# A change to a kernel

A Trainium2 kernel in Tile for eight cores. Each change is traced through the code before it is run; then its result is given, and at the end why.

## The inputs

From the reference program:

~~~python
kernel_name = 'mk_xattn_ffn_d1_seqx_r4_635667'
~~~

The reference program's inputs, by name, type and shape, before any split over the cores:

~~~text
x: bfloat16 [2, 1024, 256]
ctx_1024: bfloat16 [2, 64, 256]
L0_xattn_Wq: bfloat16 [256, 256]
L0_xattn_bq: bfloat16 [256]
L0_xattn_Wk: bfloat16 [256, 256]
L0_xattn_bk: bfloat16 [256]
L0_xattn_Wv: bfloat16 [256, 256]
L0_xattn_bv: bfloat16 [256]
L0_ffn_Wq: bfloat16 [256, 512]
L0_ffn_Wkv: bfloat16 [256, 1024]
L0_ffn_Ws: bfloat16 [256, 8]
L0_ffn_Wo: bfloat16 [8, 64, 256]
L0_ffn_bo: bfloat16 [8, 256]
~~~

## The kernel

This version passes the check below.

~~~python
import numpy as np
import concourse.bass as bass
from concourse import mybir
from concourse.libnrt import PhysicalAddress
from concourse.masks import make_identity
from concourse.replica_groups import (
    get_dma_mask_from_physical,
    logical_to_physical_core_id,
)
AF = mybir.ActivationFunctionType
ALU = mybir.AluOpType
AX = mybir.AxisListType
BF = mybir.dt.bfloat16
F32 = mybir.dt.float32
POOL = mybir.EngineType.Pool
SP = mybir.EngineType.SP
EPS = 1e-5
CHIP = [list(range(8))]
PAIRS = 4
KV = 512 + 520
def input_shard_spec():
    return {
        "x": ("core_a", ("core_b", "hbm"), None),
        "ctx_1024": ("core_a", None, None),
    }
def _place(arm):
    rank = arm.logical % 8
    base = arm.logical - rank
    return rank, [logical_to_physical_core_id(base + q, arm.node_id_4) for q in range(8)]
class _InOrder:
    def __init__(self, tc, engine):
        self._tc, self._engine = tc, engine
    def __getattr__(self, name):
        call = getattr(self._engine, name)
        return lambda *a, **k: self._tc.keep_in_program_order(call(*a, **k))
def kernel(tc, ins, outs):
    nc = tc.nc
    pe, act, dve, pool = (_InOrder(tc, e) for e in (nc.tensor, nc.scalar, nc.vector, nc.gpsimd))
    out = outs[0]
    with (
        tc.sbuf_pool(name="const", bufs=1) as cp,
        tc.sbuf_pool(name="pt", bufs=3) as ptp,
        tc.psum_pool(name="ps", bufs=1) as pp,
    ):
        def sb(shape, name, dt=BF):
            return cp.tile(shape, dt, name=name)
        ctx = sb([64, 256], "ctx")
        x_sb = sb([128, 2, 256], "x_sb")
        wq = sb([128, 2, 256], "wq")
        wk = sb([128, 2, 256], "wk")
        wv = sb([128, 2, 256], "wv")
        bq = sb([128, 2], "bq")
        bv = sb([1, 256], "bv")
        wqf = sb([128, 2, 512], "wqf")
        wkvf = sb([128, 2, 1024], "wkvf")
        ws = sb([128, 2, 8], "ws")
        wo = sb([128, 4, 256], "wo")
        bo = sb([8, 256], "bo")
        for dst, src in (
            (wk, ins["L0_xattn_Wk"][:, :].rearrange("(k p) c -> p k c", p=128)),
            (ctx, ins["ctx_1024"][0]),
            (wq, ins["L0_xattn_Wq"][:, :].rearrange("(k p) c -> p k c", p=128)),
            (x_sb, ins["x"][0].rearrange("(p j) c -> p j c", j=2)),
            (wv, ins["L0_xattn_Wv"][:, :].rearrange("(k p) c -> p k c", p=128)),
            (bq, ins["L0_xattn_bq"][:].rearrange("(k p) -> p k", p=128)),
            (bv, ins["L0_xattn_bv"][:].unsqueeze(0)),
            (wkvf, ins["L0_ffn_Wkv"][:, :].rearrange("(k p) d -> p k d", p=128)),
            (wqf, ins["L0_ffn_Wq"][:, :].rearrange("(k p) d -> p k d", p=128)),
            (ws, ins["L0_ffn_Ws"][:, :].rearrange("(k p) h -> p k h", p=128)),
            (wo, ins["L0_ffn_Wo"][:, :, :].flatten().rearrange("(g p e) -> p g e", p=128, e=256)),
            (bo, ins["L0_ffn_bo"][:, :]),
        ):
            nc.sync.dma_start(out=dst[:], in_=src)
        nhalf = sb([128, 1], "nhalf", F32)
        dve.memset(nhalf[:], -0.5)
        warm = sb([128, 1], "warm")
        act.activation(warm[:], nhalf[:], AF.Exp)
        ones = sb([1, 64], "ones")
        dve.memset(ones[:], 1.0)
        ident = sb([128, 128], "ident")
        make_identity(nc, ident[:])
        qz = [sb([128, PAIRS, 2, 128], f"qz{j}") for j in range(2)]
        for j in range(2):
            dve.memset(qz[j][:], 0.0)
        kvo = [sb([128, KV], f"kvo{j}") for j in range(2)]
        kvr = [sb([128, 3, KV], f"kvr{j}") for j in range(2)]
        for j in range(2):
            pool.memset(kvo[j][:, 512:].rearrange("p (b e) -> p b e", e=65)[:, :, 64:65], 1.0)
        every = [sb([128, 8, 256], f"every{j}") for j in range(2)]
        identf = sb([128, 128], "identf", F32)
        pool.tensor_copy(identf[:], ident[:])
        def ps_s(shape, name, dt=F32):
            return pp.tile(shape, dt, name=name, tag="s", bufs=2)
        def ps_a(i, shape, name, dt=F32):
            return pp.tile(shape, dt, name=name, tag=f"a{i}")
        def ptr(out_ap, in_ap, n=128):
            pe.transpose(out_ap, in_ap, ident[:n, :n])
        wkT_ps = ps_a(0, [128, 2, 256], "wkT_ps", BF)
        for c in range(2):
            for k in range(2):
                ptr(wkT_ps[:, c, k * 128:(k + 1) * 128], wk[:, k, c * 128:(c + 1) * 128])
        ctxT_ps = ps_a(1, [128, 2, 64], "ctxT_ps", BF)
        for c in range(2):
            ptr(ctxT_ps[:, c], ctx[:, c * 128:(c + 1) * 128], 64)
        wkT = sb([128, 2, 256], "wkT")
        act.copy(wkT[:, 0], wkT_ps[:, 0])
        dve.tensor_copy(wkT[:, 1], wkT_ps[:, 1])
        ctxT = sb([128, 2, 64], "ctxT")
        dve.tensor_copy(ctxT[:], ctxT_ps[:])
        wqm = sb([128, 2], "wqm", F32)
        wqmb = sb([128, 2, 2], "wqmb")
        junk = sb([128, 256], "junk")
        for k in range(2):
            act.activation(junk[:], wq[:, k], AF.Copy, scale=-1.0 / 256, accum_out=wqm[:, k:k + 1])
        dve.tensor_copy(wqmb[:, 0], wqm[:])
        dve.tensor_tensor(wqmb[:, 1], wqm[:], wqmb[:, 0], op=ALU.subtract)
        kc_ps = ps_a(3, [128, 2, 64], "kc_ps")
        for m in range(2):
            for k in range(2):
                pe.matmul(kc_ps[:, m], wkT[:, k, m * 128:(m + 1) * 128], ctxT[:, k], start=(k == 0), stop=(k == 1))
        kc = sb([128, 2, 2, 64], "kc")
        dve.tensor_copy(kc[:, 0], kc_ps[:])
        dve.tensor_tensor(kc[:, 1], kc_ps[:], kc[:, 0], op=ALU.subtract)
        xT_ps = ps_a(2, [128, 2, 256], "xT_ps", BF)
        for j in range(2):
            for c in range(2):
                ptr(xT_ps[:, c, j * 128:(j + 1) * 128], x_sb[:, j, c * 128:(c + 1) * 128])
        xT = sb([128, 2, 256], "xT")
        act.copy(xT[:], xT_ps[:])
        st = [sb([128, 6], f"st{i}", F32) for i in range(4)]
        mv = [sb([128, 2], f"mv{i}", F32) for i in range(4)]
        rs = [sb([128, 1], f"rs{i}", F32) for i in range(4)]
        def layernorm_stats(i, src):
            dve.bn_stats(st[i][:], src)
            dve.bn_aggr(mv[i][:], st[i][:])
            dve.tensor_scalar(rs[i][:], mv[i][:, 1:2], EPS, None, op0=ALU.add)
            pool.tensor_tensor(rs[i][:], rs[i][:], nhalf[:], op=ALU.pow)
        for j in range(2):
            layernorm_stats(j, x_sb[:, j])
        m_ps = ps_a(0, [128, 2, 64], "m_ps")
        for m in range(2):
            for half in range(2):
                for k in range(2):
                    pe.matmul(m_ps[:, m], wq[:, k, m * 128:(m + 1) * 128], kc[:, half, k], start=(half + k == 0), stop=False)
            for a, b in ((0, 0), (1, 0), (0, 1)):
                for k in range(2):
                    pe.matmul(m_ps[:, m], wqmb[:, a, k:k + 1].to_broadcast([128, 128]), kc[:, b, k], start=False, stop=(b + k == 2))
        bqk_ps = ps_a(1, [128, 64], "bqk_ps")
        for half in range(2):
            for k in range(2):
                pe.matmul(bqk_ps[:], bq[:, k:k + 1].to_broadcast([128, 128]), kc[:, half, k], start=(half + k == 0), stop=(half + k == 2))
        m_sb = sb([128, 2, 2, 64], "m_sb")
        dve.tensor_copy(m_sb[:, 0], m_ps[:])
        dve.tensor_tensor(m_sb[:, 1], m_ps[:], m_sb[:, 0], op=ALU.subtract)
        bqk = sb([128, 64], "bqk", F32)
        act.copy(bqk[:], bqk_ps[:])
        wvT_ps = ps_s([128, 2, 256], "wvT_ps", BF)
        for k in range(2):
            for c in range(2):
                ptr(wvT_ps[:, c, k * 128:(k + 1) * 128], wv[:, k, c * 128:(c + 1) * 128])
        wvT = sb([128, 2, 256], "wvT")
        act.copy(wvT[:], wvT_ps[:])
        t1 = sb([128, 2, 64], "t1", F32)
        nmax = sb([128, 2], "nmax", F32)
        pc = sb([128, 2, 64], "pc")
        pcs = sb([128, 2], "pcs", F32)
        pcr = sb([128, 2], "pcr", F32)
        pcT = sb([64, 2, 128], "pcT")
        x1 = sb([128, 2, 256], "x1", F32)
        h2 = sb([128, 2, 256], "h2")
        h2T = [sb([128, 2, 128], f"h2T{j}") for j in range(2)]
        mu2 = [mv[2 + j][:, 0:1] for j in range(2)]
        for j in range(2):
            sc_ps = ps_a(2 + j, [128, 64], f"sc_ps{j}")
            for half in range(2):
                for k in range(2):
                    pe.matmul(sc_ps[:], xT[:, k, j * 128:(j + 1) * 128], m_sb[:, half, k], start=(half + k == 0), stop=(half + k == 2))
            dve.scalar_tensor_tensor(t1[:, j], sc_ps[:], rs[j][:], bqk[:], op0=ALU.mult, op1=ALU.add)
            dve.tensor_reduce(nmax[:, j:j + 1], t1[:, j], axis=AX.X, op=ALU.max, negate=True)
            act.activation(pc[:, j], t1[:, j], AF.Exp, bias=nmax[:, j:j + 1], accum_out=pcs[:, j:j + 1])
        vc_ps = ps_s([64, 256], "vc_ps")
        for k in range(2):
            pe.matmul(vc_ps[:], ctxT[:, k], wvT[:, k], start=(k == 0), stop=False)
        pe.matmul(vc_ps[:], ones[:], bv[:], start=False, stop=True)
        vc = sb([64, 2, 256], "vc")
        act.copy(vc[:, 0], vc_ps[:])
        dve.tensor_tensor(vc[:, 1], vc_ps[:], vc[:, 0], op=ALU.subtract)
        av_ps = [None, None]
        for j in range(2):
            pcT_ps = ps_a(j, [64, 128], f"pcT_ps{j}", BF)
            ptr(pcT_ps[:], pc[:, j])
            dve.tensor_copy(pcT[:, j], pcT_ps[:])
            dve.reciprocal(pcr[:, j:j + 1], pcs[:, j:j + 1])
            av_ps[j] = ps_a(2 + j, [128, 256], f"av_ps{j}")
            for half in range(2):
                pe.matmul(av_ps[j][:], pcT[:, j], vc[:, half], start=(half == 0), stop=(half == 1))
        for j in range(2):
            dve.scalar_tensor_tensor(x1[:, j], av_ps[j][:], pcr[:, j:j + 1], x_sb[:, j], op0=ALU.mult, op1=ALU.add)
            layernorm_stats(2 + j, x1[:, j])
        def normalize(j):
            dve.tensor_scalar(h2[:, j], x1[:, j], mu2[j], rs[2 + j][:], op0=ALU.subtract, op1=ALU.mult)
            h2T_ps = ps_a(j, [128, 2, 128], f"h2T_ps{j}", BF)
            for c in range(2):
                ptr(h2T_ps[:, c], h2[:, j, c * 128:(c + 1) * 128])
            act.copy(h2T[j][:], h2T_ps[:])
        def project_k(j):
            k_ps = ps_a(2 + j, [128, PAIRS, 128], f"k_ps{j}")
            for p in range(PAIRS):
                for k in range(2):
                    pe.matmul(k_ps[:, p], wkvf[:, k, p * 128:(p + 1) * 128], h2T[j][:, k], start=(k == 0), stop=(k == 1))
            (dve.tensor_copy if j else act.copy)(kvo[j][:, 0:512].rearrange("p (g n) -> p g n", g=PAIRS), k_ps[:])
        def project_v(j):
            v_ps = ps_a(j, [128, 512], f"v_ps{j}")
            for k in range(2):
                pe.matmul(v_ps[:], h2T[j][:, k], wkvf[:, k, 512:1024], start=(k == 0), stop=(k == 1))
            dve.tensor_copy(kvo[j][:, 512:].rearrange("p (b e) -> p b e", e=65)[:, :, 0:64], v_ps[:].rearrange("p (b e) -> p b e", e=64))
        def project_q(j):
            q_ps = ps_a(2, [128, PAIRS, 128], "q_ps1") if j else ps_s([128, PAIRS, 128], "q_ps0")
            for p in range(PAIRS):
                for k in range(2):
                    pe.matmul(q_ps[:, p], wqf[:, k, p * 128:(p + 1) * 128], h2T[j][:, k], start=(k == 0), stop=(k == 1))
            act.copy(qz[j][0:64, :, 0], q_ps[0:64])
            dve.tensor_copy(qz[j][64:128, :, 1], q_ps[64:128])
        normalize(0)
        project_k(0)
        normalize(1)
        project_v(0)
        project_q(0)
        project_k(1)
        project_v(1)
        project_q(1)
        with tc.collective(replica_groups=CHIP, shared_outs=[t[:] for t in kvr], sems=2) as cc:
            for arm in tc.SwitchCoreId([POOL], n=256):
                r, phys = _place(arm)
                first = r - r % 4
                mask = 0xFFFF
                for q in range(first, first + 4):
                    mask &= get_dma_mask_from_physical(phys[r], phys[q])
                for j in range(2):
                    dsts = [
                        bass.Dst(
                            kvr[j][:, (r - q) % 4 - 1, :],
                            rid=arm.pa.rid,
                            pnc=PhysicalAddress.from_phys(phys[q]).pnc,
                            write_sem=cc.sems[j].sem,
                        )
                        for q in range(first, first + 4)
                        if q != r
                    ]
                    assert mask == 0xFFFF
                    cc.remote_dma_fused([bass.RemoteDMATransfer(dma_engine_mask=mask, srcs=[kvo[j][:]], dsts=dsts)])
            for j in range(2):
                cc.wait_inc(cc.sems[j], 48, acquire=[kvr[j][:]])
        units = []
        def unit(p, src, j):
            units.append((p, src, j))
        for t, j in ((0, 0), (1, 0), (0, 1), (1, 1)):
            for p in range(PAIRS):
                unit(p, kvo[t][:], j)
        for t in range(2):
            for x in range(3):
                for p in range(PAIRS):
                    unit(p, kvr[t][:, x], 0)
        for p in range(PAIRS):
            for t in range(2):
                for x in range(3):
                    unit(p, kvr[t][:, x], 1)
        last = {(u[0], u[2]): i for i, u in enumerate(units)}
        groups = [range(i, i + 4) for i in range(0, len(units), 4)]
        s_of, e_of = {}, {}
        def scores(i):
            s = s_of[i] = ps_s([128, 4, 2, 128], "s")
            for n, u in enumerate(groups[i]):
                p, src, j = units[u]
                pe.matmul(s[:, n], src[:, p * 128:(p + 1) * 128], qz[j][:, p], start=True, stop=True)
        def exps(i):
            e = e_of[i] = ptp.tile([128, 4, 2, 128], BF, name="e")
            act.activation(e[:], s_of.pop(i)[:], AF.Exp, scale=0.125)
        acc = [None] * 3
        opened = set()
        def acc_of(p, j):
            return acc[j][:, p] if p < 3 else acc[2][:, j]
        def values(i):
            e = e_of.pop(i)
            for n, u in enumerate(groups[i]):
                p, src, j = units[u]
                va = src[:, 512 + p * 130:512 + (p + 1) * 130].rearrange("p (h e) -> p h e", h=2)
                bank = j if p < 3 else 2
                for h in range(2):
                    pe.matmul(acc_of(p, j)[:, h], e[:, n, h], va[:, h], start=bank not in opened, stop=(u == last[p, j]), skip_group_check=True)
                    opened.add(bank)
        hs = sb([128, 2, 8], "hs", F32)
        hsT = sb([8, 2, 128], "hsT")
        h2f = sb([128, 2, 256], "h2f", F32)
        h2fT = sb([128, 2, 2, 128], "h2fT", F32)
        wsf = sb([128, 2, 8], "wsf", F32)
        sg = sb([128, 2, 8], "sg", F32)
        def head_1():
            pool.tensor_copy(wsf[:], ws[:])
            for j in range(2):
                dve.tensor_scalar(h2f[:, j], x1[:, j], mu2[j], rs[2 + j][:], op0=ALU.subtract, op1=ALU.mult)
        def head_2():
            h2fT_ps = ps_a(3, [128, 2, 2, 128], "h2fT_ps", F32)
            for j in range(2):
                for c in range(2):
                    pe.transpose(h2fT_ps[:, j, c], h2f[:, j, c * 128:(c + 1) * 128], identf[:])
            dve.tensor_copy(h2fT[:], h2fT_ps[:])
        def head_3():
            z_ps = ps_a(3, [128, 2, 8], "z_ps")
            for j in range(2):
                for k in range(2):
                    pe.matmul(z_ps[:, j], h2fT[:, j, k], wsf[:, k], start=(k == 0), stop=(k == 1))
            z = sb([128, 2, 8], "z", F32)
            dve.tensor_copy(z[:], z_ps[:])
            return z
        def head_4(z):
            ez = sb([128, 2, 8], "ez", F32)
            act.activation(ez[:], z[:], AF.Exp, scale=-1.0)
            dve.tensor_scalar(ez[:], ez[:], 1.0, None, op0=ALU.add)
            dve.reciprocal(sg[:], ez[:])
            top = sb([128, 2, 8], "top", F32)
            rest = sb([128, 2, 8], "rest", F32)
            hsb = sb([128, 2, 8], "hsb")
            for j in range(2):
                dve.max(top[:, j], sg[:, j])
            dve.memset(top[:, :, 3:8], 2.0)
            for j in range(2):
                dve.match_replace(out=rest[:, j], in_to_replace=top[:, j], in_values=sg[:, j], imm_value=-1.0)
            dve.scalar_tensor_tensor(hs[:], rest[:], 0.0, sg[:], op0=ALU.is_lt, op1=ALU.mult)
            dve.tensor_copy(hsb[:], hs[:])
            return hsb
        def head_5(hsb):
            hsT_ps = ps_a(3, [8, 2, 128], "hsT_ps", BF)
            for j in range(2):
                ptr(hsT_ps[:, j], hsb[:, j])
            dve.tensor_copy(hsT[:], hsT_ps[:])
        o2 = {(j, p): sb([128, 2, 64], f"o2{j}{p}") for j in range(2) for p in range(PAIRS)}
        o2T = {(j, p): sb([128, 128], f"o2T{j}{p}") for j in range(2) for p in range(PAIRS)}
        y = [sb([128, 256], f"y{j}") for j in range(2)]
        def weigh(j, p):
            a = acc_of(p, j)
            w = sb([128, 2], f"w{j}{p}", F32)
            dve.reciprocal(w[:], a[:, :, 64])
            dve.tensor_tensor(w[:], w[:], hs[:, j, 2 * p:2 * p + 2], op=ALU.mult)
            dve.tensor_tensor(o2[j, p][:], a[:, :, 0:64], w[:].unsqueeze(2).to_broadcast([128, 2, 64]), op=ALU.mult)
        def turn(j, p):
            o2T_ps = ps_a(3, [128, 128], f"o2T_ps{j}{p}", BF)
            ptr(o2T_ps[:], o2[j, p][:].rearrange("p h e -> p (h e)"))
            dve.tensor_copy(o2T[j, p][:], o2T_ps[:])
        y_ps = [None, None]
        def open_y(j):
            y_ps[j] = ps_a(0, [128, 256], f"y_ps{j}") if j else ps_a(3, [128, 256], f"y_ps{j}")
            pe.matmul(y_ps[j][:], hsT[:, j], bo[:], start=True, stop=False, skip_group_check=True)
        def project(j, p):
            pe.matmul(y_ps[j][:], o2T[j, p][:], wo[:, p], start=False, stop=(p == PAIRS - 1), skip_group_check=True)
        def send(j):
            dve.tensor_tensor(y[j][:], y_ps[j][:], x1[:, j], op=ALU.add)
            rows = out[:, :, :].flatten().rearrange("(r p j f) -> j p r f", r=8, p=128, j=2)[j]
            with tc.collective(replica_groups=CHIP, shared_outs=[every[j][:]], sems=1, stream=f"rows{j}") as cc:
                for arm in tc.SwitchCoreId([POOL, SP], n=256):
                    r, phys = _place(arm)
                    if r:
                        cc.remote_dma_fused([
                            bass.RemoteDMATransfer(
                                dma_engine_mask=get_dma_mask_from_physical(phys[r], phys[0]),
                                srcs=[y[j][:]],
                                dsts=[bass.Dst(every[j][:, r, :], rid=arm.pa.rid, pnc=PhysicalAddress.from_phys(phys[0]).pnc, write_sem=cc.sems[0].sem)],
                            )
                        ])
                    else:
                        nc.sync.dma_start(out=rows[:, 0], in_=y[j][:])
                        cc.wait_entry_barrier(synchronizes=[every[j][:]])
                        cc.wait_inc(cc.sems[0], 3 * 16 + 4 * 8, acquire=[every[j][:]])
                        nc.sync.dma_start(out=rows[:, 1:8], in_=every[j][:, 1:8])
        z, hsb = [], []
        side = {
            1: [head_1],
            2: [head_2],
            3: [lambda: z.append(head_3())],
            4: [lambda: hsb.append(head_4(z[0]))],
            6: [lambda: head_5(hsb[0])],
            9: [lambda: [weigh(0, p) for p in range(PAIRS)]],
            10: [lambda: [turn(0, p) for p in range(2)]],
            11: [lambda: [turn(0, p) for p in range(2, PAIRS)], lambda: open_y(1), lambda: weigh(1, 0)],
            12: [lambda: open_y(0), lambda: [project(0, p) for p in range(PAIRS)], lambda: send(0), lambda: weigh(1, 1)],
            13: [lambda: turn(1, 0), lambda: turn(1, 1)],
            14: [lambda: project(1, 0), lambda: project(1, 1), lambda: weigh(1, 2), lambda: turn(1, 2)],
        }
        scores(0)
        exps(0)
        scores(1)
        n = len(groups)
        for j in range(2):
            acc[j] = ps_a(2 * j, [128, 3, 2, 65], f"acc{j}")
        acc[2] = ps_a(1, [128, 2, 2, 65], "acc2")
        for i in range(n):
            if i:
                exps(i)
            if i + 2 < n:
                scores(i + 2)
            values(i)
            for f in side.get(i, ()):
                f()
        project(1, 2)
        weigh(1, 3)
        turn(1, 3)
        project(1, 3)
        send(1)
~~~

## The check

Each version is built for the chip and then run in the instruction-level simulator with its race detector on. The run must end, and the outputs must be finite and agree with the reference within bounds. A version can fail by a data race, a semaphore race, a deadlock, NaN or inf, wrong values, a read of memory that it has not written, or a refusal by the build. The simulator fills memory that was never written with NaN and refuses most reads of bytes that still belong to an earlier tile. Tile gives a tile its slot at its first write; tiles of one tag take their slots in the order in which the code first writes them, while other ready work may be reordered; a deadlock over slots is found when the kernel is built. The race detector takes semaphore waits and drains, with what follows from them, as order. Queue order serves between TensorE's matmuls and transposes, except in the row-tile case below; on another engine it does not order a compute instruction's write after an earlier compute instruction's read, whatever the distance. It also counts as data races, when nothing orders them, two engines on one PSUM bank and 32-partition quadrant, reads included; two matmuls from different row tiles of one tiling mode into one bank and quadrant; and two Pool instructions in which different Q7 cores both read or both write the same 16 partitions, the cores being counted from each operand's start partition. A wait on an engine's compute instruction covers its earlier compute instructions. Most reads of SBUF or PSUM bytes last written under another tensor's name are refused, padding included.

## Change 1, to the kernel above

~~~diff
--- before.py
+++ after.py
@@ -75,7 +75,7 @@
         dve.memset(nhalf[:], -0.5)
         warm = sb([128, 1], "warm")
         act.activation(warm[:], nhalf[:], AF.Exp)
-        ones = sb([1, 64], "ones")
+        ones = sb([128, 128], "ones")
         dve.memset(ones[:], 1.0)
         ident = sb([128, 128], "ident")
         make_identity(nc, ident[:])
@@ -95,48 +95,61 @@
             return pp.tile(shape, dt, name=name, tag=f"a{i}")
         def ptr(out_ap, in_ap, n=128):
             pe.transpose(out_ap, in_ap, ident[:n, :n])
-        wkT_ps = ps_a(0, [128, 2, 256], "wkT_ps", BF)
+        def keep_warm(dump, n):
+            for _ in range(n):
+                pe.matmul(dump, ones[:], ones[:], start=True, stop=True, skip_group_check=True)
+        kc_ps = ps_a(3, [128, 512], "kc_ps")
+        keep_warm(kc_ps[:, 384:512], 18)
+        wkT = sb([128, 2, 256], "wkT")
+        wkT_ps = [ps_a(c, [128, 256], f"wkT_ps{c}", BF) for c in range(2)]
         for c in range(2):
             for k in range(2):
-                ptr(wkT_ps[:, c, k * 128:(k + 1) * 128], wk[:, k, c * 128:(c + 1) * 128])
-        ctxT_ps = ps_a(1, [128, 2, 64], "ctxT_ps", BF)
+                ptr(wkT_ps[c][:, k * 128:(k + 1) * 128], wk[:, k, c * 128:(c + 1) * 128])
+        ctxT_ps = ps_a(2, [128, 2, 64], "ctxT_ps", BF)
         for c in range(2):
             ptr(ctxT_ps[:, c], ctx[:, c * 128:(c + 1) * 128], 64)
-        wkT = sb([128, 2, 256], "wkT")
-        act.copy(wkT[:, 0], wkT_ps[:, 0])
-        dve.tensor_copy(wkT[:, 1], wkT_ps[:, 1])
+        act.copy(wkT[:, 0], wkT_ps[0][:])
+        dve.tensor_copy(wkT[:, 1], wkT_ps[1][:])
         ctxT = sb([128, 2, 64], "ctxT")
         dve.tensor_copy(ctxT[:], ctxT_ps[:])
+        keep_warm(kc_ps[:, 384:512], 4)
         wqm = sb([128, 2], "wqm", F32)
         wqmb = sb([128, 2, 2], "wqmb")
         junk = sb([128, 256], "junk")
         for k in range(2):
             act.activation(junk[:], wq[:, k], AF.Copy, scale=-1.0 / 256, accum_out=wqm[:, k:k + 1])
+        kcv = kc_ps[:, 0:128].rearrange("p (m s) -> p m s", m=2)
+        for m in range(2):
+            for k in range(2):
+                pe.matmul(kcv[:, m], wkT[:, k, m * 128:(m + 1) * 128], ctxT[:, k], start=(k == 0), stop=(k == 1))
+        kc = sb([128, 2, 2, 64], "kc")
+        dve.tensor_copy(kc[:, 0], kcv)
+        dve.tensor_tensor(kc[:, 1], kcv, kc[:, 0], op=ALU.subtract)
         dve.tensor_copy(wqmb[:, 0], wqm[:])
         dve.tensor_tensor(wqmb[:, 1], wqm[:], wqmb[:, 0], op=ALU.subtract)
-        kc_ps = ps_a(3, [128, 2, 64], "kc_ps")
-        for m in range(2):
-            for k in range(2):
-                pe.matmul(kc_ps[:, m], wkT[:, k, m * 128:(m + 1) * 128], ctxT[:, k], start=(k == 0), stop=(k == 1))
-        kc = sb([128, 2, 2, 64], "kc")
-        dve.tensor_copy(kc[:, 0], kc_ps[:])
-        dve.tensor_tensor(kc[:, 1], kc_ps[:], kc[:, 0], op=ALU.subtract)
-        xT_ps = ps_a(2, [128, 2, 256], "xT_ps", BF)
+        xT_ps = ps_s([128, 2, 256], "xT_ps", BF)
         for j in range(2):
             for c in range(2):
                 ptr(xT_ps[:, c, j * 128:(j + 1) * 128], x_sb[:, j, c * 128:(c + 1) * 128])
         xT = sb([128, 2, 256], "xT")
         act.copy(xT[:], xT_ps[:])
+        wvT_ps = ps_s([128, 2, 256], "wvT_ps", BF)
+        for k in range(2):
+            for c in range(2):
+                ptr(wvT_ps[:, c, k * 128:(k + 1) * 128], wv[:, k, c * 128:(c + 1) * 128])
+        wvT = sb([128, 2, 256], "wvT")
+        act.copy(wvT[:], wvT_ps[:])
         st = [sb([128, 6], f"st{i}", F32) for i in range(4)]
         mv = [sb([128, 2], f"mv{i}", F32) for i in range(4)]
         rs = [sb([128, 1], f"rs{i}", F32) for i in range(4)]
-        def layernorm_stats(i, src):
-            dve.bn_stats(st[i][:], src)
+        def inverse_std(i):
             dve.bn_aggr(mv[i][:], st[i][:])
-            dve.tensor_scalar(rs[i][:], mv[i][:, 1:2], EPS, None, op0=ALU.add)
+            pool.tensor_scalar(rs[i][:], mv[i][:, 1:2], EPS, None, op0=ALU.add)
             pool.tensor_tensor(rs[i][:], rs[i][:], nhalf[:], op=ALU.pow)
         for j in range(2):
-            layernorm_stats(j, x_sb[:, j])
+            dve.bn_stats(st[j][:], x_sb[:, j])
+        for j in range(2):
+            inverse_std(j)
         m_ps = ps_a(0, [128, 2, 64], "m_ps")
         for m in range(2):
             for half in range(2):
@@ -154,12 +167,13 @@
         dve.tensor_tensor(m_sb[:, 1], m_ps[:], m_sb[:, 0], op=ALU.subtract)
         bqk = sb([128, 64], "bqk", F32)
         act.copy(bqk[:], bqk_ps[:])
-        wvT_ps = ps_s([128, 2, 256], "wvT_ps", BF)
+        vc_ps = ps_a(2, [128, 512], "vc_ps")
         for k in range(2):
-            for c in range(2):
-                ptr(wvT_ps[:, c, k * 128:(k + 1) * 128], wv[:, k, c * 128:(c + 1) * 128])
-        wvT = sb([128, 2, 256], "wvT")
-        act.copy(wvT[:], wvT_ps[:])
+            pe.matmul(vc_ps[:64, 0:256], ctxT[:, k], wvT[:, k], start=(k == 0), stop=False)
+        pe.matmul(vc_ps[:64, 0:256], ones[0:1, 0:64], bv[:], start=False, stop=True)
+        vc = sb([64, 2, 256], "vc")
+        act.copy(vc[:, 0], vc_ps[:64, 0:256])
+        dve.tensor_tensor(vc[:, 1], vc_ps[:64, 0:256], vc[:, 0], op=ALU.subtract)
         t1 = sb([128, 2, 64], "t1", F32)
         nmax = sb([128, 2], "nmax", F32)
         pc = sb([128, 2, 64], "pc")
@@ -171,86 +185,90 @@
         h2T = [sb([128, 2, 128], f"h2T{j}") for j in range(2)]
         mu2 = [mv[2 + j][:, 0:1] for j in range(2)]
         for j in range(2):
-            sc_ps = ps_a(2 + j, [128, 64], f"sc_ps{j}")
+            sc_ps = ps_a(3 - 3 * j, [128, 64], f"sc_ps{j}")
             for half in range(2):
                 for k in range(2):
                     pe.matmul(sc_ps[:], xT[:, k, j * 128:(j + 1) * 128], m_sb[:, half, k], start=(half + k == 0), stop=(half + k == 2))
             dve.scalar_tensor_tensor(t1[:, j], sc_ps[:], rs[j][:], bqk[:], op0=ALU.mult, op1=ALU.add)
             dve.tensor_reduce(nmax[:, j:j + 1], t1[:, j], axis=AX.X, op=ALU.max, negate=True)
             act.activation(pc[:, j], t1[:, j], AF.Exp, bias=nmax[:, j:j + 1], accum_out=pcs[:, j:j + 1])
-        vc_ps = ps_s([64, 256], "vc_ps")
+        dump = ps_a(1, [128, 512], "dump")
+        wsm_ps = dump[:, 128:136]
         for k in range(2):
-            pe.matmul(vc_ps[:], ctxT[:, k], wvT[:, k], start=(k == 0), stop=False)
-        pe.matmul(vc_ps[:], ones[:], bv[:], start=False, stop=True)
-        vc = sb([64, 2, 256], "vc")
-        act.copy(vc[:, 0], vc_ps[:])
-        dve.tensor_tensor(vc[:, 1], vc_ps[:], vc[:, 0], op=ALU.subtract)
+            pe.matmul(wsm_ps, ones[:], ws[:, k], start=(k == 0), stop=(k == 1))
+        wsf = sb([128, 2, 8], "wsf", F32)
+        keep_warm(dump[:, 384:512], 8)
         av_ps = [None, None]
         for j in range(2):
-            pcT_ps = ps_a(j, [64, 128], f"pcT_ps{j}", BF)
-            ptr(pcT_ps[:], pc[:, j])
-            dve.tensor_copy(pcT[:, j], pcT_ps[:])
+            pcT_ps = dump[0:64, 0:64].bitcast(BF) if j == 0 else ps_s([64, 128], "pcT_ps1", BF)[:]
+            ptr(pcT_ps, pc[:, j])
+            dve.tensor_copy(pcT[:, j], pcT_ps)
             dve.reciprocal(pcr[:, j:j + 1], pcs[:, j:j + 1])
             av_ps[j] = ps_a(2 + j, [128, 256], f"av_ps{j}")
             for half in range(2):
                 pe.matmul(av_ps[j][:], pcT[:, j], vc[:, half], start=(half == 0), stop=(half == 1))
+        keep_warm(dump[:, 384:512], 6)
+        x1T = sb([128, 2, 2, 128], "x1T", F32)
+        x1T_ps = [ps_a(0, [128, 2, 128], "x1T_ps0"), None]
         for j in range(2):
             dve.scalar_tensor_tensor(x1[:, j], av_ps[j][:], pcr[:, j:j + 1], x_sb[:, j], op0=ALU.mult, op1=ALU.add)
-            layernorm_stats(2 + j, x1[:, j])
+            dve.bn_stats(st[2 + j][:], x1[:, j])
+            if j == 0:
+                inverse_std(2)
+            if j:
+                x1T_ps[1] = ps_s([128, 2, 128], "x1T_ps1")
+            for c in range(2):
+                pe.transpose(x1T_ps[j][:, c], x1[:, j, c * 128:(c + 1) * 128], identf[:])
+            act.copy(x1T[:, j], x1T_ps[j][:])
         def normalize(j):
             dve.tensor_scalar(h2[:, j], x1[:, j], mu2[j], rs[2 + j][:], op0=ALU.subtract, op1=ALU.mult)
-            h2T_ps = ps_a(j, [128, 2, 128], f"h2T_ps{j}", BF)
+        def turn_h2(j):
+            h2T_ps = ps_s([128, 2, 128], f"h2T_ps{j}", BF) if j else ps_a(1, [128, 2, 128], f"h2T_ps{j}", BF)
             for c in range(2):
                 ptr(h2T_ps[:, c], h2[:, j, c * 128:(c + 1) * 128])
             act.copy(h2T[j][:], h2T_ps[:])
+        z = sb([128, 2, 8], "z", F32)
+        z_ps = ps_a(2, [128, 2, 8], "z_ps")
+        def logits(j):
+            for k in range(2):
+                pe.matmul(z_ps[:, j], x1T[:, j, k], wsf[:, k], start=(k == 0), stop=(k == 1))
         def project_k(j):
-            k_ps = ps_a(2 + j, [128, PAIRS, 128], f"k_ps{j}")
+            k_ps = ps_a(3 - j, [128, PAIRS, 128], f"k_ps{j}")
             for p in range(PAIRS):
                 for k in range(2):
                     pe.matmul(k_ps[:, p], wkvf[:, k, p * 128:(p + 1) * 128], h2T[j][:, k], start=(k == 0), stop=(k == 1))
             (dve.tensor_copy if j else act.copy)(kvo[j][:, 0:512].rearrange("p (g n) -> p g n", g=PAIRS), k_ps[:])
         def project_v(j):
-            v_ps = ps_a(j, [128, 512], f"v_ps{j}")
+            v_ps = ps_a(0, [128, 512], "v_ps1") if j else ps_s([128, 512], "v_ps0")
             for k in range(2):
                 pe.matmul(v_ps[:], h2T[j][:, k], wkvf[:, k, 512:1024], start=(k == 0), stop=(k == 1))
             dve.tensor_copy(kvo[j][:, 512:].rearrange("p (b e) -> p b e", e=65)[:, :, 0:64], v_ps[:].rearrange("p (b e) -> p b e", e=64))
-        def project_q(j):
-            q_ps = ps_a(2, [128, PAIRS, 128], "q_ps1") if j else ps_s([128, PAIRS, 128], "q_ps0")
-            for p in range(PAIRS):
+        def project_q(j, q_ps, pairs):
+            for i, p in enumerate(pairs):
                 for k in range(2):
-                    pe.matmul(q_ps[:, p], wqf[:, k, p * 128:(p + 1) * 128], h2T[j][:, k], start=(k == 0), stop=(k == 1))
-            act.copy(qz[j][0:64, :, 0], q_ps[0:64])
-            dve.tensor_copy(qz[j][64:128, :, 1], q_ps[64:128])
+                    pe.matmul(q_ps[:, i], wqf[:, k, p * 128:(p + 1) * 128], h2T[j][:, k], start=(k == 0), stop=(k == 1))
+        def pad_q(copy, j, q_ps, pairs, heads=range(2)):
+            for h in heads:
+                copy(qz[j][h * 64:(h + 1) * 64, pairs[0]:pairs[-1] + 1, h], q_ps[h * 64:(h + 1) * 64])
+        dve.scalar_tensor_tensor(wsf[:], wsm_ps.unsqueeze(1).to_broadcast([128, 2, 8]), -1.0 / 256, ws[:], op0=ALU.mult, op1=ALU.add)
         normalize(0)
+        inverse_std(3)
+        logits(0)
+        turn_h2(0)
+        normalize(1)
         project_k(0)
-        normalize(1)
+        turn_h2(1)
+        q0a = ps_a(0, [128, 2, 128], "q0a")
+        project_q(0, q0a, (0, 1))
+        pad_q(act.copy, 0, q0a, (0, 1))
+        q0b = ps_a(1, [128, 2, 128], "q0b")
+        project_q(0, q0b, (2, 3))
+        pad_q(dve.tensor_copy, 0, q0b, (2, 3))
         project_v(0)
-        project_q(0)
+        logits(1)
+        for j in range(2):
+            dve.tensor_scalar(z[:, j], z_ps[:, j], rs[2 + j][:], None, op0=ALU.mult)
         project_k(1)
-        project_v(1)
-        project_q(1)
-        with tc.collective(replica_groups=CHIP, shared_outs=[t[:] for t in kvr], sems=2) as cc:
-            for arm in tc.SwitchCoreId([POOL], n=256):
-                r, phys = _place(arm)
-                first = r - r % 4
-                mask = 0xFFFF
-                for q in range(first, first + 4):
-                    mask &= get_dma_mask_from_physical(phys[r], phys[q])
-                for j in range(2):
-                    dsts = [
-                        bass.Dst(
-                            kvr[j][:, (r - q) % 4 - 1, :],
-                            rid=arm.pa.rid,
-                            pnc=PhysicalAddress.from_phys(phys[q]).pnc,
-                            write_sem=cc.sems[j].sem,
-                        )
-                        for q in range(first, first + 4)
-                        if q != r
-                    ]
-                    assert mask == 0xFFFF
-                    cc.remote_dma_fused([bass.RemoteDMATransfer(dma_engine_mask=mask, srcs=[kvo[j][:]], dsts=dsts)])
-            for j in range(2):
-                cc.wait_inc(cc.sems[j], 48, acquire=[kvr[j][:]])
         units = []
         def unit(p, src, j):
             units.append((p, src, j))
@@ -290,37 +308,15 @@
                     pe.matmul(acc_of(p, j)[:, h], e[:, n, h], va[:, h], start=bank not in opened, stop=(u == last[p, j]), skip_group_check=True)
                     opened.add(bank)
         hs = sb([128, 2, 8], "hs", F32)
+        hsb = sb([128, 2, 8], "hsb")
         hsT = sb([8, 2, 128], "hsT")
-        h2f = sb([128, 2, 256], "h2f", F32)
-        h2fT = sb([128, 2, 2, 128], "h2fT", F32)
-        wsf = sb([128, 2, 8], "wsf", F32)
-        sg = sb([128, 2, 8], "sg", F32)
-        def head_1():
-            pool.tensor_copy(wsf[:], ws[:])
-            for j in range(2):
-                dve.tensor_scalar(h2f[:, j], x1[:, j], mu2[j], rs[2 + j][:], op0=ALU.subtract, op1=ALU.mult)
-        def head_2():
-            h2fT_ps = ps_a(3, [128, 2, 2, 128], "h2fT_ps", F32)
-            for j in range(2):
-                for c in range(2):
-                    pe.transpose(h2fT_ps[:, j, c], h2f[:, j, c * 128:(c + 1) * 128], identf[:])
-            dve.tensor_copy(h2fT[:], h2fT_ps[:])
-        def head_3():
-            z_ps = ps_a(3, [128, 2, 8], "z_ps")
-            for j in range(2):
-                for k in range(2):
-                    pe.matmul(z_ps[:, j], h2fT[:, j, k], wsf[:, k], start=(k == 0), stop=(k == 1))
-            z = sb([128, 2, 8], "z", F32)
-            dve.tensor_copy(z[:], z_ps[:])
-            return z
-        def head_4(z):
-            ez = sb([128, 2, 8], "ez", F32)
-            act.activation(ez[:], z[:], AF.Exp, scale=-1.0)
+        ez = sb([128, 2, 8], "ez", F32)
+        def head_scores():
+            sg = sb([128, 2, 8], "sg", F32)
             dve.tensor_scalar(ez[:], ez[:], 1.0, None, op0=ALU.add)
             dve.reciprocal(sg[:], ez[:])
             top = sb([128, 2, 8], "top", F32)
             rest = sb([128, 2, 8], "rest", F32)
-            hsb = sb([128, 2, 8], "hsb")
             for j in range(2):
                 dve.max(top[:, j], sg[:, j])
             dve.memset(top[:, :, 3:8], 2.0)
@@ -328,31 +324,31 @@
                 dve.match_replace(out=rest[:, j], in_to_replace=top[:, j], in_values=sg[:, j], imm_value=-1.0)
             dve.scalar_tensor_tensor(hs[:], rest[:], 0.0, sg[:], op0=ALU.is_lt, op1=ALU.mult)
             dve.tensor_copy(hsb[:], hs[:])
-            return hsb
-        def head_5(hsb):
-            hsT_ps = ps_a(3, [8, 2, 128], "hsT_ps", BF)
+        def turn_scores():
+            hsT_ps = ps_a(1, [8, 2, 128], "hsT_ps", BF)
             for j in range(2):
                 ptr(hsT_ps[:, j], hsb[:, j])
             dve.tensor_copy(hsT[:], hsT_ps[:])
-        o2 = {(j, p): sb([128, 2, 64], f"o2{j}{p}") for j in range(2) for p in range(PAIRS)}
-        o2T = {(j, p): sb([128, 128], f"o2T{j}{p}") for j in range(2) for p in range(PAIRS)}
+        o2 = [sb([128, PAIRS, 2, 64], f"o2{j}") for j in range(2)]
+        o2T = [sb([128, PAIRS, 128], f"o2T{j}") for j in range(2)]
         y = [sb([128, 256], f"y{j}") for j in range(2)]
-        def weigh(j, p):
-            a = acc_of(p, j)
-            w = sb([128, 2], f"w{j}{p}", F32)
-            dve.reciprocal(w[:], a[:, :, 64])
-            dve.tensor_tensor(w[:], w[:], hs[:, j, 2 * p:2 * p + 2], op=ALU.mult)
-            dve.tensor_tensor(o2[j, p][:], a[:, :, 0:64], w[:].unsqueeze(2).to_broadcast([128, 2, 64]), op=ALU.mult)
-        def turn(j, p):
-            o2T_ps = ps_a(3, [128, 128], f"o2T_ps{j}{p}", BF)
-            ptr(o2T_ps[:], o2[j, p][:].rearrange("p h e -> p (h e)"))
-            dve.tensor_copy(o2T[j, p][:], o2T_ps[:])
+        def weigh(j, p, n=1):
+            a = acc[j][:, p:p + n] if p < 3 else acc[2][:, j:j + 1]
+            w = sb([128, n, 2], f"w{j}{p}", F32)
+            dve.reciprocal(w[:], a[:, :, :, 64])
+            dve.tensor_tensor(w[:], w[:], hs[:, j, 2 * p:2 * (p + n)].rearrange("p (n h) -> p n h", h=2), op=ALU.mult)
+            dve.tensor_tensor(o2[j][:, p:p + n], a[:, :, :, 0:64], w[:].unsqueeze(3).to_broadcast([128, n, 2, 64]), op=ALU.mult)
+        def turn(j, p, n=1):
+            o2T_ps = ps_a(1, [128, n, 128], f"o2T_ps{j}{p}", BF)
+            for i in range(n):
+                ptr(o2T_ps[:, i], o2[j][:, p + i].rearrange("p h e -> p (h e)"))
+            dve.tensor_copy(o2T[j][:, p:p + n], o2T_ps[:])
         y_ps = [None, None]
         def open_y(j):
-            y_ps[j] = ps_a(0, [128, 256], f"y_ps{j}") if j else ps_a(3, [128, 256], f"y_ps{j}")
+            y_ps[j] = ps_a(3 if j else 1, [128, 256], f"y_ps{j}")
             pe.matmul(y_ps[j][:], hsT[:, j], bo[:], start=True, stop=False, skip_group_check=True)
         def project(j, p):
-            pe.matmul(y_ps[j][:], o2T[j, p][:], wo[:, p], start=False, stop=(p == PAIRS - 1), skip_group_check=True)
+            pe.matmul(y_ps[j][:], o2T[j][:, p], wo[:, p], start=False, stop=(p == PAIRS - 1), skip_group_check=True)
         def send(j):
             dve.tensor_tensor(y[j][:], y_ps[j][:], x1[:, j], op=ALU.add)
             rows = out[:, :, :].flatten().rearrange("(r p j f) -> j p r f", r=8, p=128, j=2)[j]
@@ -372,27 +368,51 @@
                         cc.wait_entry_barrier(synchronizes=[every[j][:]])
                         cc.wait_inc(cc.sems[0], 3 * 16 + 4 * 8, acquire=[every[j][:]])
                         nc.sync.dma_start(out=rows[:, 1:8], in_=every[j][:, 1:8])
-        z, hsb = [], []
         side = {
-            1: [head_1],
-            2: [head_2],
-            3: [lambda: z.append(head_3())],
-            4: [lambda: hsb.append(head_4(z[0]))],
-            6: [lambda: head_5(hsb[0])],
-            9: [lambda: [weigh(0, p) for p in range(PAIRS)]],
-            10: [lambda: [turn(0, p) for p in range(2)]],
-            11: [lambda: [turn(0, p) for p in range(2, PAIRS)], lambda: open_y(1), lambda: weigh(1, 0)],
-            12: [lambda: open_y(0), lambda: [project(0, p) for p in range(PAIRS)], lambda: send(0), lambda: weigh(1, 1)],
-            13: [lambda: turn(1, 0), lambda: turn(1, 1)],
-            14: [lambda: project(1, 0), lambda: project(1, 1), lambda: weigh(1, 2), lambda: turn(1, 2)],
+            2: [head_scores],
+            4: [turn_scores],
+            9: [lambda: weigh(0, 0, 3), lambda: weigh(0, 3)],
+            10: [lambda: turn(0, 0, 4)],
+            11: [lambda: open_y(0), lambda: [project(0, p) for p in range(PAIRS)], lambda: weigh(1, 0), lambda: send(0)],
+            12: [lambda: open_y(1), lambda: weigh(1, 1)],
+            13: [lambda: turn(1, 0, 2)],
+            14: [lambda: project(1, 0), lambda: weigh(1, 2), lambda: turn(1, 2)],
         }
         scores(0)
         exps(0)
+        q1 = ps_a(1, [128, PAIRS, 128], "q1")
+        project_q(1, q1, range(PAIRS))
+        pad_q(act.copy, 1, q1, range(PAIRS), (0,))
+        pad_q(dve.tensor_copy, 1, q1, range(PAIRS), (1,))
         scores(1)
+        project_v(1)
+        with tc.collective(replica_groups=CHIP, shared_outs=[t[:] for t in kvr], sems=2) as cc:
+            for arm in tc.SwitchCoreId([POOL], n=256):
+                r, phys = _place(arm)
+                first = r - r % 4
+                mask = 0xFFFF
+                for q in range(first, first + 4):
+                    mask &= get_dma_mask_from_physical(phys[r], phys[q])
+                for j in range(2):
+                    dsts = [
+                        bass.Dst(
+                            kvr[j][:, (r - q) % 4 - 1, :],
+                            rid=arm.pa.rid,
+                            pnc=PhysicalAddress.from_phys(phys[q]).pnc,
+                            write_sem=cc.sems[j].sem,
+                        )
+                        for q in range(first, first + 4)
+                        if q != r
+                    ]
+                    assert mask == 0xFFFF
+                    cc.remote_dma_fused([bass.RemoteDMATransfer(dma_engine_mask=mask, srcs=[kvo[j][:]], dsts=dsts)])
+            for j in range(2):
+                cc.wait_inc(cc.sems[j], 48, acquire=[kvr[j][:]])
+        act.activation(ez[:], z[:], AF.Exp, scale=-1.0)
         n = len(groups)
-        for j in range(2):
-            acc[j] = ps_a(2 * j, [128, 3, 2, 65], f"acc{j}")
-        acc[2] = ps_a(1, [128, 2, 2, 65], "acc2")
+        acc[0] = ps_a(3, [128, 3, 2, 65], "acc0")
+        acc[1] = ps_a(2, [128, 3, 2, 65], "acc1")
+        acc[2] = ps_a(0, [128, 2, 2, 65], "acc2")
         for i in range(n):
             if i:
                 exps(i)
@@ -401,6 +421,7 @@
             values(i)
             for f in side.get(i, ()):
                 f()
+        project(1, 1)
         project(1, 2)
         weigh(1, 3)
         turn(1, 3)
~~~

### Trace

1. Hunks in order.
   - `ones` becomes [128,128].
   - `keep_warm` is added. `kc_ps` becomes a full a3 bank. `wkT_ps` splits over a0 and a1, `ctxT_ps` moves to a2, `xT_ps` goes to tag s, and `wvT_ps`, still on tag s, stands earlier.
   - `layernorm_stats` becomes `inverse_std`, with its add on Pool.
   - `vc_ps` moves to a2, `sc_ps` to a3 and a0.
   - A shared tile `dump` on a1 holds a column sum, warm-up output and `pcT_ps0`.
   - `x1T` replaces `h2f`/`h2fT`, and the logits are formed from raw x1.
   - K, V and Q projections change banks. Q is split for j=0, and q1, v1 and the collective come after `scores(0)`.
   - The accumulators move to a3, a2 and a0. `weigh` and `turn` take several pairs, and `side` is rescheduled.

2. `ones` and `kc_ps`. `keep_warm(kc_ps[:, 384:512], 18)` has K=128, M=128, N=128, which is legal, and `dve.memset(ones[:], 1.0)` covers all operands first. Could the later warm-ups damage the sum in `kcv` (columns 0:128)? The four extra matmuls are issued before the `kcv` loop, and `pe` keeps program order. Within the loop, m=0 closes at k=1 before m=1 starts with `start`. The PSUM page of the Trainium skill says `first_mm` clears bits and not data, so columns 0:64 survive. The bias row uses `ones[0:1, 0:64]`: K=1, M=64, as before.

3. Order of first writes per tag.
   - a0: wkT_ps0, m_ps, sc_ps1, x1T_ps0, q0a, v_ps1, acc2.
   - a1: wkT_ps1, bqk_ps, dump, h2T_ps0, q0b, q1, hsT_ps, o2T(0), y_ps0, o2T(1,0), o2T(1,2), o2T(1,3).
   - a2: ctxT_ps, vc_ps, av_ps0, z_ps, k_ps1, acc1.
   - a3: kc_ps, sc_ps0, av_ps1, k_ps0, acc0, y_ps1.
   - s: xT, wvT, pcT1, x1T1, h2T1, v0, then the scores.

   Space: s is 2 x 4096 B (four banks) and a0 to a3 are four more, eight in all as before.

4. Does any of these need a slot whose holder is read only later in program order? z_ps to k_ps1: the two `dve.tensor_scalar(z[:, j], z_ps[:, j], ...)` stand before `project_k(1)`. dump to h2T_ps0: the last reader is the `wsf` line, which stands before `normalize(0)`. av_ps1 to k_ps0: x1 for j=1 is formed earlier. v_ps1 to acc2: the DVE copy is inside `project_v(1)`, before `values(0)`. acc0 to y_ps1: `weigh(0, ...)` is at 9 and `open_y(1)` at 12. y_ps0 to o2T(1,0): `send(0)` at 11 reads y_ps0 and the turn is at 13. Every holder's last reader precedes the next first write, so no cycle forms.

5. `dump` in detail. Columns 128:136 take two matmuls of `ones` by `ws[:, k]`, start at k=0 and stop at k=1, with nothing between. Eight warm-ups write 384:512. `dump[0:64, 0:64].bitcast(BF)` is 64 fp32 columns, so 128 bf16 columns at bytes 0:256, clear of 512:544 where the sum lies. A bf16 transpose writes pairs as aligned words and clears the bank's bits; its run is even and aligned, and the sum is already closed, so its data stays. Does DVE collide with PE in this bank? All are one tile, and Tile orders accesses of two engines to a bank within a tensor, so the six later warm-ups wait for the `pcT` copy and the `wsf` read waits for them. All these have row start 0, so no different row tiles arise.

6. The logits. The old form was ((x1 - mu) rs) @ ws. The new `wsf` is ws - sum(ws)/256, with the sum over both 128-row halves replicated to all partitions by `ones`. x1 @ wsf = x1 @ ws - mu * sum(ws), because mu is the row mean over 256. Multiplying by `rs[2 + j]` gives the same value. x1T, wsf and PSUM are all fp32, so the top-three choice sees rounding of similar size. The operands of the `wsf` instruction are one PSUM input and one SBUF input, which VectorE may take.

7. `inverse_std`. Pool reads `mv` (SBUF), writes `rs`, then applies pow in place. Both Pool instructions start at partition 0 with 128 rows, so each core touches only its own 16 partitions. DVE order is bn_stats 2, aggr 2, x1 of j=1, bn_stats 3, wsf, `normalize(0)`, aggr 3, `normalize(1)`. `rs[3]` is therefore produced before `normalize(1)` needs it, and the semaphores are Tile's.

8. The Q split. `project_q(0, q0a, (0, 1))` writes index i = 0, 1, and `pad_q` copies to `qz[0][..., 0:2, h]`; q0b goes to 2:4. The shapes are [64,2,128] on both sides, at partitions 0 and 64. q1 fills all four pairs, ACT taking head 0 and DVE head 1, in different quadrants. The zero halves come from the memset.

9. Are moved reads served? `scores(0)` uses kvo0 K and qz0, written before it. `scores(1)` needs kvo1 K from `project_k(1)`, which is earlier. `scores(2)`, at i=0, needs qz1, written by then. `values(1)` needs V of kvo1; `project_v(1)` stands before the loop. The collective stands after `project_v(1)`, so both sources are complete in dataflow. kvr is first read by group 4, whose scores are issued at i=2, after the waits of 48 = 3 x 16, unchanged. `ez` is written from z before `head_scores` at 2.

10. Tail by hand. There are 64 units in 16 groups. Groups 4-9 finish j=0, so `weigh(0, 0, 3)` at 9 is complete. Groups 10-15 give j=1 six units per pair: p0 ends in 11, p1 in 12, p2 in 14, p3 in 15. The weighs stand at 11, 12, 14 and after the loop. `turn(1, 0, 2)` at 13 covers p 0 and 1; the projections 0, 1, 2, 3 follow their turns, and p=3 carries stop. `hsT` is ready from 4.

11. Is the batched `weigh` a legal shape? For n=3 it is [128,3,2,64]: three free dims, and a[:, :, :, 0:64] has steps 130, 65, 1. The VectorE operand page gives `s3s3d3_tt` as three 3-D patterns. If the partition dim counted, n and h would still fold, since 130 = 2 x 65 for acc, 128 = 2 x 64 for o2 and 2 = 2 x 1 for w. Whether the builder folds them is not printed. `o2T_ps` with n=4 is 1024 B, within one bank.

12. The `opened` logic goes by bank index 0 to 2 and each accumulator still has its own tag, so one `start` per bank holds. The row sends keep their counts 3*16 + 4*8.

13. Weighing. No fault was found. The riskiest new access is the shared `dump` bank, closed by step 5's disjoint bytes and by the `wsf` read before `normalize(0)`. Residual doubt lies with the fp32-to-bf16 bitcast and the batched access patterns at build. The forecast is a pass.

Verdict before the run: it passes the check (chance of passing: 83 in 100).

### Result

The version passed the check.

## Why change 1 passed

A near version deadlocked:

~~~text
concourse.bass_interp.DeadlockException: Deadlock detected!
Tile dump_305 (needed by I-306, InstMatmult from kernel.py::35) is waiting for a slot of tag 'a1' of pool 'ps' (bufs=1); all of that tag's slots are held by wsm_ps_301.
If the tiles on a line above must be live at the same time, raise bufs= for their tag or give some of them another tag.
Core 0, ins I-307, InstMatmult from kernel.py::35 deadlocked waiting for instruction I-306, InstMatmult from kernel.py::35 to start in instruction I-307
Core 0, ins I-308, InstMatmult from kernel.py::35 deadlocked waiting for instruction I-307, InstMatmult from kernel.py::35 to start in instruction I-308
[cut]
~~~

From that version to this one:

~~~diff
--- before.py
+++ after.py
@@ -193,9 +193,9 @@
             dve.tensor_reduce(nmax[:, j:j + 1], t1[:, j], axis=AX.X, op=ALU.max, negate=True)
             act.activation(pc[:, j], t1[:, j], AF.Exp, bias=nmax[:, j:j + 1], accum_out=pcs[:, j:j + 1])
-        wsm_ps = ps_a(1, [128, 8], "wsm_ps")
+        dump = ps_a(1, [128, 512], "dump")
+        wsm_ps = dump[:, 128:136]
         for k in range(2):
-            pe.matmul(wsm_ps[:], ones[:], ws[:, k], start=(k == 0), stop=(k == 1))
+            pe.matmul(wsm_ps, ones[:], ws[:, k], start=(k == 0), stop=(k == 1))
         wsf = sb([128, 2, 8], "wsf", F32)
-        dump = ps_a(1, [128, 512], "dump")
         keep_warm(dump[:, 384:512], 8)
         av_ps = [None, None]
@@ -251,5 +251,5 @@
             for h in heads:
                 copy(qz[j][h * 64:(h + 1) * 64, pairs[0]:pairs[-1] + 1, h], q_ps[h * 64:(h + 1) * 64])
-        dve.scalar_tensor_tensor(wsf[:], wsm_ps[:].unsqueeze(1).to_broadcast([128, 2, 8]), -1.0 / 256, ws[:], op0=ALU.mult, op1=ALU.add)
+        dve.scalar_tensor_tensor(wsf[:], wsm_ps.unsqueeze(1).to_broadcast([128, 2, 8]), -1.0 / 256, ws[:], op0=ALU.mult, op1=ALU.add)
         normalize(0)
         inverse_std(3)
~~~

The easiest place to break was tag `a1`, which has one slot. The column sum is read only by `dve.scalar_tensor_tensor(wsf[:], wsm_ps.unsqueeze(1)...`, placed after both `x1` iterations. `dve` and `pe` are kept in program order, so that read stands behind `dve.tensor_copy(pcT[:, j], pcT_ps)`. For j == 0 that copy needs a transpose into `dump`, which `pe` issues after `keep_warm(dump[:, 384:512], 8)`.

The near version gave the sum its own tile, `wsm_ps = ps_a(1, [128, 8], "wsm_ps")`, and then allocated `dump` on the same tag. The message says `dump_305`, needed by I-306, waits for a slot of `a1` held by `wsm_ps_301`. Releasing it needed the `wsf` read, which needed the `pcT` copy, which needed PE work behind I-306: a closed circle. The message names the slot and its holder; the rest of the circle comes from the code.

Here `dump` is allocated first and `wsm_ps = dump[:, 128:136]` is a view of it, so no second slot is asked for between the sum and its read. The bytes also hold: the sum is at 512:544, the bf16 transpose at 0:256 and the warm-up output at 1536:2048, and the sum's group has closed.

On a chip. No chip run of this version is shown, and a pass in the simulator leaves that open.

The trace in hindsight. The forecast was right. Step 4 decided it: it tested six handovers, at least one on each one-slot tag, for a holder whose last read comes after the next first write, and for `dump` found the `wsf` line before `normalize(0)`. Step 5 supplied the disjoint bytes within the tile. Neither step said that separate tiles for the sum and the warm-up would have closed a circle. The run settles step 13's doubts: the bitcast and the batched access patterns were accepted by the build. Whether the builder folds them, which step 11 left open, the run does not show.

To carry over. When scratch and a result share a tag with one slot, find the result's last reader on its in-order engine, and check that nothing ahead of that reader needs the tag's next tile; if something does, make both views of one tile with disjoint bytes, move the reader ahead of that work, or, as the message says, raise `bufs=` or give one of them another tag.
